# A change to a kernel

A Trainium2 kernel in raw Bass. Each change is traced through the code before it is run; then its result is given, and at the end why.

## The inputs

From the reference program:

~~~python
kernel_name = 'mk_macaron_d1_jaxref_r8_33ab12'
_drawn_inputs = setup_inputs
def setup_inputs(seed: int=0):
    np.random.seed(seed)
    _w = jnp.asarray
    def _L0_attn_setup():
        import jax, jax.numpy as jnp
        import numpy as np
        B, N, D = (4, 512, 128)
        EPS = 1e-05
        key = jax.random.key(seed)
        kx, kq, kk, kv, ka, kg, ko = jax.random.split(key, 7)
        s = D ** (-0.5)
        return {'x': jax.random.normal(kx, (B, N, D), dtype=jnp.float32), 'gamma': jnp.ones((D,), dtype=jnp.float32), 'wq': jax.random.normal(kq, (D, D), dtype=jnp.float32) * s, 'wk': jax.random.normal(kk, (D, D), dtype=jnp.float32) * s, 'wv': jax.random.normal(kv, (D, D), dtype=jnp.float32) * s, 'wa': jax.random.normal(ka, (D, 2 * D), dtype=jnp.float32) * s, 'wg': jax.random.normal(kg, (D, D), dtype=jnp.float32) * s, 'wo': jax.random.normal(ko, (D, D), dtype=jnp.float32) * s}
    _L0_attn_in = _L0_attn_setup()
    def _L0_ffn_setup():
        import jax, jax.numpy as jnp
        import numpy as np
        BLOCK = 16
        _GRID = jnp.array([0.0, 0.5, 1.0, 1.5, 2.0, 3.0, 4.0, 6.0], dtype=jnp.float32)
        _MID = jnp.array([0.25, 0.75, 1.25, 1.75, 2.5, 3.5, 5.0], dtype=jnp.float32)
        def fp4_quant_dequant(x):
            shape = x.shape
            xb = x.reshape(shape[:-1] + (shape[-1] // BLOCK, BLOCK))
            scale = jnp.max(jnp.abs(xb), axis=-1, keepdims=True) / 6.0
            scale = jnp.maximum(scale, jnp.float32(1e-12))
            xn = xb / scale
            idx = jnp.searchsorted(_MID, jnp.abs(xn))
            q = _GRID[idx] * jnp.sign(xn) * scale
            return q.reshape(shape)
        def fp4_linear(x, w):
            xq = fp4_quant_dequant(x)
            wq = fp4_quant_dequant(w)
            return jnp.einsum('bsk,nk->bsn', xq, wq)
        key = jax.random.key(seed)
        k1, k2, k3, k4 = jax.random.split(key, 4)
        H, I = (128, 352)
        x = jax.random.normal(k1, (4, 512, H), dtype=jnp.float32)
        w_gate = jax.random.normal(k2, (I, H), dtype=jnp.float32) * 0.02
        w_up = jax.random.normal(k3, (I, H), dtype=jnp.float32) * 0.02
        w_down = jax.random.normal(k4, (H, I), dtype=jnp.float32) * 0.02
        return {'x': x, 'w_gate': w_gate, 'w_up': w_up, 'w_down': w_down}
    _L0_ffn_in = _L0_ffn_setup()
    _d = {'L0_attn_x': _L0_attn_in['x'], 'L0_attn_gamma': _L0_attn_in['gamma'], 'L0_attn_wq': _L0_attn_in['wq'], 'L0_attn_wk': _L0_attn_in['wk'], 'L0_attn_wv': _L0_attn_in['wv'], 'L0_attn_wa': _L0_attn_in['wa'], 'L0_attn_wg': _L0_attn_in['wg'], 'L0_attn_wo': _L0_attn_in['wo'], 'L0_ffn_w_gate': _L0_ffn_in['w_gate'], 'L0_ffn_w_up': _L0_ffn_in['w_up'], 'L0_ffn_w_down': _L0_ffn_in['w_down']}
    _x0 = _d['L0_attn_x']
    _d['L0_attn_x'] = jax.random.normal(jax.random.fold_in(jax.random.key(seed), 1), (8, 256, 128), dtype=_x0.dtype)
    del _x0
    return _d
def setup_inputs(seed=0):
    import zlib
    import numpy as np
    out = dict(_drawn_inputs(seed))
    spreads = {'L0_attn_gamma': (1.0, 0.2)}
    factors = {'L0_ffn_w_gate': 4.936, 'L0_ffn_w_up': 4.626, 'L0_ffn_w_down': 4.722}
    for name, (base, spread) in spreads.items():
        noise = np.random.default_rng([zlib.crc32(name.encode()), seed]).standard_normal(out[name].shape)
        drawn = base * np.exp(spread * noise) if base else spread * noise
        out[name] = jnp.asarray(drawn.astype(out[name].dtype))
    for name, factor in factors.items():
        out[name] = (out[name] * factor).astype(out[name].dtype)
    return out
~~~

## The kernel

This version passes the check below. Parts that the changes do not touch are left out, as marked.

~~~python
from contextlib import ExitStack
import concourse.bass as bass
import numpy as np
from concourse import mybir
ALU = mybir.AluOpType
ACT = mybir.ActivationFunctionType
AX = mybir.AxisListType
F32 = mybir.dt.float32
BF16 = mybir.dt.bfloat16
I32 = mybir.dt.int32
P = 128
BANK = 512
BLOCK = 16
EPS = 1e-5
SIXTH = float(np.float32(1.0 / 6.0))
SCALE_MIN = 1e-12
TIE_DOWN = 1.0 + 2.0 ** -22
SQUARE_SCALE = float(2.0 ** 11 / np.sqrt(6.0))
FOURTH_SCALE = 2 * SQUARE_SCALE
# ... lines 20 to 22 left out
def wait(eng, sem, value):
    if isinstance(value, int) and value <= 0:
        return
    eng.wait_ge(sem, value)
def macaron(nc, x, gamma, wq, wk, wv, wa, wg, wo, w_gate, w_up, w_down, out):
    B, N, D = x.shape
    I = w_gate.shape[0]
    assert D == P and N == 2 * P
    TILES = B * N // P
    PAIRS = TILES // 2
    PD = 2 * D
    PI = 2 * I
    QC = PD + PI
    QB = QC // BLOCK
    CH = [(c, min(P, I - c)) for c in range(0, I, P)]
    NCH = len(CH)
    GU_COLS = 2 * NCH * D
    W_COLS = GU_COLS + I
    REST = CH[-1][1]
    LOADS = 4
    TL = TILES // LOADS
    CHUNK = BANK
    CHUNKS = B * N // CHUNK
    CHUNK_TILES = CHUNK // P
    AHEAD = 4
    BATCHES = (((0, 1), (1, 1), (2, 2)), ((0, 2), (2, 2)))
    FIRST_ROUND = (0, len(BATCHES[0]) + PAIRS)
# ... lines 50 to 52 left out
    with ExitStack() as ctx:
        def sb(name, shape, dt=F32):
            return ctx.enter_context(nc.sbuf_tensor(name, shape, dt))
        def sem(name):
            return ctx.enter_context(nc.semaphore(name))
        psum = ctx.enter_context(nc.psum_tensor("psum", [P, 8, BANK], F32))
        x_tok = sb("x_tok", [P, TILES, D])
        ident = sb("ident", [P, P])
        minus_half = sb("minus_half", [P, TILES])
# ... lines 62 to 71 left out
        gate_T = sb("gate_T", [P, I])
        up_T = sb("up_T", [P, I])
        down_T = sb("down_T", [P, NCH, D])
        gamma_col = sb("gamma_col", [P, 1])
        gamma_s = sb("gamma_s", [P, 1])
        proj_raw = sb("proj_raw", [P, 6, D])
# ... lines 78 to 92 stand in the diff
        q_fp4 = sb("q_fp4", [P, 2, QC])
        pre_T = sb("pre_T", [P, AHEAD, PD])
# ... lines 95 to 101 stand in the diff
        gate = sb("gate", [P, 2, N])
        q_gate = sb("q_gate", [P, L])
        kv = sb("kv", [P, L])
# ... lines 105 to 113 left out
        a_norm = tangent
        y_out = kv
        GATE, UP, TT, SQ, DN = 0, 1, 3, 5, 7
# ... lines 117 to 120 left out
        A_XT = 5
        LOW, HIGH = (3, 4, 0, 1), (5, 6, 2, 7)
        OUT = HIGH
        x_in = [sem(f"x_in{n}") for n in range(LOADS)]
# ... lines 125 to 131 left out
        ident_ready = sem("ident_ready")
# ... lines 133 to 139 left out
        w_valued = sem("w_valued")
# ... lines 141 to 143 left out
        w_fp4ed = sem("w_fp4ed")
        w_turned = sem("w_turned")
        w_ready = sem("w_ready")
# ... lines 147 to 149 left out
        pair_stated = sem("pair_stated")
        pair_varied = sem("pair_varied")
        norm_squared = sem("norm_squared")
        mean_turned = sem("mean_turned")
        norm_ready = sem("norm_ready")
        x_normed = sem("x_normed")
        q_amaxed = sem("q_amaxed")
        q_scaled = sem("q_scaled")
# ... lines 158 to 161 left out
        q_rounded = sem("q_rounded")
        q_fp4ed = sem("q_fp4ed")
        q_turned = sem("q_turned")
# ... lines 165 to 171 left out
        a_normed = sem("a_normed")
        a_turned = sem("a_turned")
        a_T_ready = sem("a_T_ready")
        projected = sem("projected")
# ... lines 176 to 215 left out
        def round_of(f, s):
            return FIRST_ROUND[f] + len(BATCHES[f]) + s
# ... lines 218 to 223 left out
        def q_slot(f, s):
            return (len(BATCHES[f]) + s) % 2
# ... lines 226 to 229 left out
        def spread(ap, n):
            return ap.unsqueeze(2).to_broadcast([P, n, BLOCK])
        block = ctx.enter_context(nc.Block())
        @block.sync
        def _(sp):
# ... lines 235 to 245 left out
            for i in range(PAIRS):
                sp.wait_ge(ffn_added, pair_of(1, i) + 1)
                sp.dma_start(out_v[:, 2 * i:2 * i + 2, :], x_tok[:, 2 * i:2 * i + 2, :]).then_inc(out_done, 16)
            sp.wait_ge(out_done, 16 * PAIRS)
        @block.tensor
        def _(pe):
            def turn_batch(f, b):
                q, (first, n) = batch(f, b), BATCHES[f][b]
                pe.wait_ge(q_fp4ed, q + 1)
                wait(pe, q_T_ready, q)
                if f > 0:
                    pe.wait_ge(y_ready, b + 1)
                for k in range(2 * n):
                    mm = nc.tensor.transpose(psum[:, TT + b % 2, k * P:(k + 1) * P], q_fp4[:, b % 2, k * D:(k + 1) * D],
                                             ident[:, :])
# ... lines 261 to 274 stand in the diff
                                                 q_fp4[:, slot, PD + t * I + at:PD + t * I + at + n], ident[:, :])
                mm.then_inc(q_turned, 1)
            def x_T(j, t):
                if j < AHEAD:
                    return pre_T[:, j, t * P:(t + 1) * P]
                return xh_T[:, j % 2, t, NCH, :]
            def gate_mm(f, j, t):
                if t == 0:
                    pe.wait_ge(q_T_ready, round_of_x(f, j) + 1)
                    if f > 0 and j == 0:
                        pe.wait_ge(y_ready, 3)
                wait(pe, silu_ready, 2 * pair_of(f, j) + t)
                nc.tensor.matmul(psum[:, GATE, 0:I], x_T(j, t), gate_T[:, :], start=True, stop=True).then_inc(gate_done, 1)
            def up_mm(f, j):
                wait(pe, hid_ready, pair_of(f, j))
                if f > 0 and j == 0:
                    pe.wait_ge(y_ready, 4)
                    pe.wait_ge(attn_added, 3)
                for t in range(2):
                    mm = nc.tensor.matmul(psum[:, UP + t, 0:I], x_T(j, t), up_T[:, :], start=True, stop=True)
                mm.then_inc(up_done, 1)
            def down_mm(f, s):
                pe.wait_ge(q_T_ready, round_of(f, s) + 1)
                wait(pe, ffn_added, pair_of(f, s))
                if f > 0 and s == 0:
                    pe.wait_ge(attn_added, 4)
                for t in range(2):
                    for c, (at, n) in enumerate(CH):
                        mm = nc.tensor.matmul(psum[:, DN, t * D:(t + 1) * D], xh_T[0:n, s % 2, t, c, :], down_T[0:n, c, :],
                                              start=(c == 0), stop=(c == NCH - 1))
                mm.then_inc(down_ready, 1)
            def turn_down_weights():
                pe.wait_ge(w_fp4ed, 2)
                for c, (at, n) in enumerate(CH):
                    mm = nc.tensor.transpose(psum[0:n, DN, c * P:(c + 1) * P],
                                             w_raw[:, GU_COLS + at:GU_COLS + at + n], ident[:, :])
# ... lines 311 to 316 stand in the diff
                    mm = nc.tensor.transpose(psum[:, A_XT, t * P:(t + 1) * P], a_norm[:, at:at + D], ident[:, :])
                mm.then_inc(a_turned, 1)
            def project(i):
                slot = i % 2
                pe.wait_ge(a_T_ready, i + 1)
                if i == 0:
                    pe.wait_ge(proj_ready, 1)
                    pe.wait_ge(hid_ready, PAIRS)
# ... lines 325 to 339 stand in the diff
                pe.wait_ge(scanned, 2 * c + 2)
                for t in range(CHUNK_TILES):
                    at = c * CHUNK + t * P
                    mm = nc.tensor.matmul(psum[:, OUT[c], t * D:(t + 1) * D], y_out[:, at:at + P], wo_sb[:, :],
# ... lines 344 to 398 stand in the diff
            project_out(0)
            project_out(1)
            turn_batch(1, 0)
            project_out(2)
            gate_mm(1, 0, 0)
            project_out(3)
            gate_mm(1, 0, 1)
            up_mm(1, 0)
            gate_mm(1, 1, 0)
            gate_mm(1, 1, 1)
# ... lines 409 to 416 stand in the diff
        @block.scalar
        def _(act):
# ... lines 419 to 427 stand in the diff
                               ).then_inc(w_ready, 1)
                nc.scalar.copy(down_T[0:REST, NCH - 1, :], psum[0:REST, DN, (NCH - 1) * P:NCH * P]).then_inc(w_ready, 1)
            def norm_x(f, j, slot, at):
                act.wait_ge(norm_ready, norm_count(f, j))
                for t in range(2):
                    tile = 2 * j + t
                    nc.scalar.activation(q_in[:, slot, at + t * D:at + (t + 1) * D], x_tok[:, tile, :], ACT.Identity,
                                         scale=norm_scale[:, tile:tile + 1], bias=norm_shift[:, tile:tile + 1]
                                         ).then_inc(x_normed, 1)
            def square_batch(f, b):
                q, n = batch(f, b), BATCHES[f][b][1] * PD
                act.wait_ge(q_valued, q + 1)
                wait(act, q_rounded, q - 1)
                if f > 0:
                    act.wait_ge(attn_added, b + 1)
                nc.scalar.activation(sq_ps[:, b % 2 * CHUNK:b % 2 * CHUNK + n], q_val[:, b % 2, 0:n], ACT.Square,
                                     scale=FOURTH_SCALE).then_inc(q_squared, 1)
            def square(f, s):
                q, (lo, hi) = round_of(f, s), cols_of(s)
                act.wait_ge(q_valued, q + 1)
                act.wait_ge(q_rounded, q)
                nc.scalar.activation(sq_ps[:, lo:hi], q_val[:, q_slot(f, s), lo:hi], ACT.Square,
                                     scale=FOURTH_SCALE).then_inc(q_squared, 1)
            def copy_batch(f, b):
                first, n = BATCHES[f][b]
                act.wait_ge(q_turned, batch(f, b) + 1)
                nc.scalar.copy(pre_T[:, first:first + n, :].rearrange("p j n -> p (j n)"), psum[:, TT + b % 2, 0:n * PD]
                               ).then_inc(q_T_ready, 1)
            def copy(f, s):
                act.wait_ge(q_turned, round_of(f, s) + 1)
                n = NCH + 1 if s + AHEAD < PAIRS else NCH
                nc.scalar.copy(xh_T[:, s % 2, :, 0:n, :].rearrange("p t c k -> p t (c k)"), psum[:, TT:TT + 2, 0:n * P]
                               ).then_inc(q_T_ready, 1)
            def silu_gate(f, j, t):
# ... lines 462 to 484 stand in the diff
                wait(act, kv_ready, i - 1)
                wait(act, q_gate_ready, i - 1)
                wait(act, radius2_ready, i - 1)
                nc.scalar.copy(qk[:, slot, :, :].rearrange("p h n -> p (h n)"), psum[:, A_QK[slot], :]).then_inc(qk_copied, 1)
                nc.scalar.activation(a_sq[:, slot, :, :].rearrange("p h n -> p (h n)"), psum[:, A_RI[slot], :],
                                     ACT.Square).then_inc(a_squared, 1)
                nc.scalar.activation(gate[:, slot, :], psum[:, A_VG[slot], N:2 * N], ACT.Silu).then_inc(gate_ready, 1)
            def norm_later(f, s):
# ... lines 493 to 509 stand in the diff
            act.dma_start(w_raw[:, GU_COLS:W_COLS], w_down).then_inc(wd_in, 16)
            act.wait_ge(warm_zero, 1)
            nc.scalar.activation(warm[:, :], warm[:, :], ACT.Silu)
            norm_x(0, 0, 0, 0)
# ... lines 514 to 559 stand in the diff
                act.wait_ge(radius2_ready, 2 * c + 2)
                nc.scalar.activation(psum[:, HIGH[c], :], radius[:, c * CHUNK:(c + 1) * CHUNK], ACT.Sqrt
                                     ).then_inc(radius_ready, 1)
            act.wait_ge(consts, 4)
            for c in range(CHUNKS):
                at = slice(c * CHUNK, (c + 1) * CHUNK)
                act.wait_ge(denom_ready, c + 1)
                nc.scalar.activation(psum[:, LOW[c], :], denom[:, at], ACT.Ln, bias=tiny[:, 0:1]).then_inc(log_ready, 1)
            for c in range(CHUNKS):
                act.wait_ge(log_ready, c + 1)
                nc.scalar.activation(psum[:, LOW[c], :], psum[:, LOW[c], :], ACT.Exp, scale=-1.0).then_inc(recip_ready, 1)
            for c in range(CHUNKS):
# ... lines 572 to 574 left out
                nc.scalar.activation(low, tangent[:, at], ACT.Arctan, scale=-2.0).then_inc(atan_ready, 1)
# ... lines 576 to 578 left out
                nc.scalar.activation(low, low, ACT.Copy, scale=float(1.0 / np.pi)).then_inc(turn_ready, 1)
            nc.scalar.activation(warm[:, :], half_pi[:, :], ACT.Silu)
            for c in range(CHUNKS):
# ... lines 582 to 584 left out
                nc.scalar.activation(sine[:, at], turns[:, at], ACT.Sin, scale=float(2 * np.pi)).then_inc(sin_ready, 1)
                act.wait_ge(abs_ready, c + 1)
                nc.scalar.activation(psum[:, LOW[c], :], cosine[:, at], ACT.Sin, scale=float(-2 * np.pi),
                                     bias=half_pi[:, 0:1]).then_inc(cos_ready, 1)
            norm_x(1, 0, 0, 0)
            norm_x(1, 1, 0, PD)
            square_batch(1, 0)
            copy_batch(1, 0)
            norm_x(1, 2, 1, 0)
# ... lines 594 to 611 stand in the diff
        @block.gpsimd
        def _(pool):
            def layer_norm_scale(f, c):
                n = CHUNK_TILES
                at = slice(c * n, (c + 1) * n)
                turned = f * CHUNKS + c + 1
                count = turned + f * PAIRS
                pool.wait_ge(varied, turned * n)
                nc.gpsimd.tensor_scalar(norm_sq[:, at], mean_var[:, at, 1], EPS, None, ALU.add).then_inc(norm_squared, 1)
# ... lines 621 to 627 stand in the diff
            def value(q, slot, lo, hi):
                n = (hi - lo) // BLOCK
                pool.wait_ge(q_inverse, q + 1)
                nc.gpsimd.tensor_tensor(blocks(q_val[:, slot, lo:hi]), blocks(q_in[:, slot, lo:hi]),
                                        spread(q_inv[:, slot, lo // BLOCK:hi // BLOCK], n), ALU.mult).then_inc(q_valued, 1)
# ... lines 633 to 655 stand in the diff
            def fp4_batch(f, b):
                fp4(batch(f, b), b % 2, 0, BATCHES[f][b][1] * PD)
            def ffn_step(f, d):
                if d < PAIRS:
                    value(round_of(f, d), q_slot(f, d), *cols_of(d))
                if 1 <= d <= PAIRS:
                    fp4(round_of(f, d - 1), q_slot(f, d - 1), *cols_of(d - 1))
                if f == 0 and 4 <= d:
                    attn_norm_scale(d - 4)
            nc.gpsimd.memset(warm[:, :], 0.0).then_inc(warm_zero, 1)
            nc.gpsimd.memset(ident[:, :], 0.0).then_inc(ident_zero, 1)
            nc.gpsimd.memset(minus_half[:, :], -0.5).then_inc(consts, 1)
# ... lines 668 to 671 left out
            nc.gpsimd.affine_select(out=ident[:, :], in_=ident[:, :], compare_op=ALU.not_equal, fill=1.0,
                                    base=0, pattern=[[-1, P]], channel_multiplier=1).then_inc(ident_ready, 1)
            pool.wait_ge(consts, 1)
# ... lines 675 to 694 stand in the diff
                                        ).then_inc(radius2_ready, 1)
                pool.wait_ge(qk_copied, i + 1)
# ... lines 697 to 707 stand in the diff
                pool.wait_ge(tangent_ready, c + 1)
                nc.gpsimd.tensor_tensor(y_half[:, at], kv[:, at], sine[:, at], ALU.mult).then_inc(kv_sined, 1)
            def sine_back(c):
                at = slice(c * CHUNK, (c + 1) * CHUNK)
                pool.wait_ge(scanned, 2 * c + 1)
                nc.gpsimd.tensor_tensor(y_half[:, at], sine[:, at], tangent[:, at], ALU.mult).then_inc(sin_back, 1)
# ... lines 714 to 719 left out
            layer_norm_scale(1, 0)
            sine_back(2)
            sine_back(3)
# ... lines 723 to 734 stand in the diff
            nc.vector.memset(psum[REST:P, TT:TT + 2, (NCH - 1) * P:NCH * P], 0.0).then_inc(h_pad, 1)
            nc.vector.memset(w_raw[REST:P, (NCH - 1) * D:NCH * D], 0.0).then_inc(w_pad, 1)
            nc.vector.memset(w_raw[REST:P, (2 * NCH - 1) * D:2 * NCH * D], 0.0).then_inc(w_pad, 1)
            def chunk_stats(f, c):
                done = f * CHUNKS + c
                wait(dve, varied, done * CHUNK_TILES)
                for t in range(CHUNK_TILES):
                    nc.vector.bn_stats(stats[:, t, :], x_tok[:, c * CHUNK_TILES + t, :]).then_inc(stated, 1)
                for t in range(CHUNK_TILES):
                    dve.wait_ge(stated, done * CHUNK_TILES + t + 1)
                    nc.vector.bn_aggr(mean_var[:, c * CHUNK_TILES + t, :], stats[:, t, :]).then_inc(varied, 1)
# ... lines 746 to 749 left out
            def round_subtract(out, sq, magic):
                return nc.vector.scalar_tensor_tensor(out=out, in0=sq, scalar=magic, in1=out, op0=ALU.add, op1=ALU.subtract)
            def scales(q, slot, lo, hi):
                a, b = lo // BLOCK, hi // BLOCK
                if lo < PD:
# ... lines 755 to 764 stand in the diff
            scales.x_tiles = {}
            for f in range(2):
                for b, (first, n) in enumerate(BATCHES[f]):
                    scales.x_tiles[batch(f, b)] = 2 * pair_of(f, first + n)
                for s in range(PAIRS - AHEAD):
                    scales.x_tiles[round_of(f, s)] = 2 * pair_of(f, s + AHEAD + 1)
            def rounding(q, slot, lo, hi, sq):
                dve.wait_ge(q_squared, q + 1)
                wait(dve, q_fp4ed, q - 1)
                round_add(q_round[:, slot, lo:hi], sq, q_val[:, slot, lo:hi], MAGIC / 4).then_inc(q_added, 1)
                dve.wait_ge(q_added, q + 1)
                round_subtract(q_round[:, slot, lo:hi], sq, MAGIC / 4).then_inc(q_rounded, 1)
            def batch_scales(f, b):
                scales(batch(f, b), b % 2, 0, BATCHES[f][b][1] * PD)
            def batch_rounding(f, b):
                n = BATCHES[f][b][1] * PD
                rounding(batch(f, b), b % 2, 0, n, sq_ps[:, b % 2 * CHUNK:b % 2 * CHUNK + n])
            def hidden(f, j):
                dve.wait_ge(silu_ready, 2 * pair_of(f, j) + 2)
                dve.wait_ge(up_done, pair_of(f, j) + 1)
                nc.vector.tensor_tensor(q_in[:, q_slot(f, j), PD:QC].rearrange("p (t n) -> p t n", t=2), silu[:, j % 2, :, :], up_ps,
                                        ALU.mult).then_inc(hid_ready, 1)
# ... lines 787 to 791 left out
            def attn_stats(i):
                dve.wait_ge(ffn_added, i + 1)
                for t in range(2):
# ... lines 795 to 803 stand in the diff
                    leave(f, d - 3)
                if 1 <= d <= PAIRS:
                    lo, hi = cols_of(d - 1)
# ... lines 807 to 816 stand in the diff
                def w_amax_scale():
                    block_amax(amax, w).then_inc(w_amaxed, 1)
                    dve.wait_ge(w_amaxed, n)
                    nc.vector.tensor_scalar(nscale, amax, -SIXTH, -SCALE_MIN, ALU.mult, ALU.min).then_inc(w_scaled, 1)
# ... lines 821 to 824 left out
                def w_value():
                    dve.wait_ge(w_inverse, n)
                    nc.vector.tensor_tensor(blocks(w), blocks(w), spread(inv, bb - ba), ALU.mult).then_inc(w_valued, 1)
# ... lines 828 to 833 left out
                def w_fp4():
                    dve.wait_ge(w_rounded, n)
# ... lines 836 to 841 stand in the diff
                nc.vector.tensor_scalar(side[:, at], psum[:, A_RI[slot], 0:N], 0.0, 0.5, ALU.is_ge, ALU.subtract
                                        ).then_inc(side_ready, 1)
                dve.wait_ge(side_ready, i + 1)
                nc.vector.tensor_tensor(real_abs[:, at], side[:, at], psum[:, A_RI[slot], 0:N], ALU.mult
# ... lines 846 to 851 left out
            w_amax_scale, w_value, w_add, w_subtract, w_fp4 = weights(1, 0, GU_COLS)
            dve.wait_ge(x_in[0], 16)
            chunk_stats(0, 0)
            dve.wait_ge(w_in, 16 * 4)
# ... lines 856 to 894 stand in the diff
            for c in range(CHUNKS):
                at = slice(c * CHUNK, (c + 1) * CHUNK)
                dve.wait_ge(radius_ready, c + 1)
                nc.vector.scalar_tensor_tensor(out=denom[:, at], in0=real_abs[:, at], scalar=2.0, in1=psum[:, HIGH[c], :],
                                               op0=ALU.mult, op1=ALU.add).then_inc(denom_ready, 1)
            for c in range(CHUNKS):
# ... lines 901 to 903 left out
                nc.vector.tensor_tensor(denom[:, at], denom[:, at], low, ALU.mult).then_inc(product_ready, 1)
                dve.wait_ge(product_ready, c + 1)
                nc.vector.tensor_tensor(low, y_half[:, at], low, ALU.mult).then_inc(t0_ready, 1)
                dve.wait_ge(t0_ready, c + 1)
                nc.vector.scalar_tensor_tensor(out=tangent[:, at], in0=denom[:, at], scalar=2.0, in1=low,
                                               op0=ALU.subtract, op1=ALU.mult).then_inc(tangent_ready, 1)
# ... lines 910 to 972 left out
            batch_rounding(1, 0)
            recombine(2)
            recombine(3)
# ... lines 976 to 985 stand in the diff
_OUTS = [((8, 256, 128), "float32")]
def kernel(**inputs):
# ... lines 988 to 1003 left out
~~~

## The check

Each version is built for the chip and then run in the instruction-level simulator with its race detector on. The run must end, and the outputs must be finite and agree with the reference within bounds. A version can fail by a data race, a semaphore race, a deadlock, NaN or inf, wrong values, a read of memory that it has not written, or a refusal by the build. The simulator fills memory that was never written with NaN and refuses most reads of bytes that still belong to an earlier tile.

## Change 1, to the kernel above

~~~diff
--- before.py
+++ after.py
@@ -78,15 +78,16 @@
         proj_w = sb("proj_w", [P, 6, D])
         wo_sb = sb("wo_sb", [P, D])
         stats = sb("stats", [P, CHUNK_TILES, 6])
-        pair_mean_var = sb("pair_mean_var", [P, PAIRS, 2, 2])
-        pair_sq = sb("pair_sq", [P, PAIRS, 2])
+        pair_mean_var = sb("pair_mean_var", [P, 2, 2, 2])
+        pair_sq = sb("pair_sq", [P, 2, 2])
+        mean = sb("mean", [P, TILES])
         mean_var = sb("mean_var", [P, TILES, 2])
         norm_sq = sb("norm_sq", [P, TILES])
         norm_shift = sb("norm_shift", [P, TILES])
         norm_scale = sb("norm_scale", [P, TILES])
         q_in = sb("q_in", [P, 2, QC])
         q_amax = sb("q_amax", [P, 2, QB])
-        q_nscale = sb("q_nscale", [P, 3, QB])
+        q_nscale = sb("q_nscale", [P, 2, QB])
         q_inv = sb("q_inv", [P, 2, QB])
         q_val = sb("q_val", [P, 2, QC])
         q_round = sb("q_round", [P, 2, QC])
@@ -95,7 +96,7 @@
         xh_T = sb("xh_T", [P, 2, 2, NCH + 1, P])
         silu = sb("silu", [P, 2, 2, I])
         L = B * N
-        a_T = sb("a_T", [P, AHEAD, PD])
+        a_T = sb("a_T", [P, 2, PD])
         a_sq = sb("a_sq", [P, 2, 2, N])
         real_abs = sb("real_abs", [P, L])
         qk = sb("qk", [P, 2, 2, N])
@@ -261,14 +262,10 @@
                 mm.then_inc(q_turned, 1)
             def turn(f, s):
                 q, slot = round_of(f, s), q_slot(f, s)
-                carried = s + AHEAD - PAIRS
                 pe.wait_ge(q_fp4ed, q + 1)
                 pe.wait_ge(q_T_ready, q)
-                if f == 0 and carried >= 0:
-                    pe.wait_ge(a_normed, 2 * carried + 2)
-                    wait(pe, a_T_ready, carried)
                 for t in range(2):
-                    if f == 0 or carried < 0:
+                    if s + AHEAD < PAIRS:
                         nc.tensor.transpose(psum[:, TT + t, NCH * P:(NCH + 1) * P], q_fp4[:, slot, t * D:(t + 1) * D], ident[:, :])
                     for c, (at, n) in enumerate(CH):
                         mm = nc.tensor.transpose(psum[0:n, TT + t, c * P:(c + 1) * P],
@@ -311,6 +308,8 @@
                 mm.then_inc(w_turned, 1)
             def turn_a(i):
                 pe.wait_ge(a_normed, 2 * i + 2)
+                if i == 0:
+                    pe.wait_ge(q_rounded, FIRST_ROUND[1])
                 wait(pe, a_T_ready, i)
                 for t in range(2):
                     at = (2 * i + t) * D
@@ -325,15 +324,13 @@
                     pe.wait_ge(silu_ready, 2 * PAIRS)
                 if i == 1:
                     pe.wait_ge(q_T_ready, FIRST_ROUND[1])
-                    pe.wait_ge(a_T_ready, AHEAD)
-                    pe.wait_ge(q_rounded, FIRST_ROUND[1])
                 wait(pe, a_squared, i - 1)
                 wait(pe, y_half_ready, i - 1)
                 wait(pe, gate_ready, i - 1)
                 wait(pe, kv_ready, i - 1)
                 for bank, half, w in ((A_RI, 0, 0), (A_RI, 1, 1), (A_QK, 0, 2), (A_QK, 1, 3), (A_VG, 0, 4), (A_VG, 1, 5)):
                     mm = nc.tensor.matmul(psum[:, bank[slot], half * N:(half + 1) * N], proj_w[:, w, :],
-                                          a_T[:, i % AHEAD, :], start=True, stop=True)
+                                          a_T[:, slot, :], start=True, stop=True)
                 mm.then_inc(projected, 1)
             def project_out(c):
                 pe.wait_ge(y_ready, c + 1)
@@ -344,55 +341,48 @@
                                           start=True, stop=True)
                 mm.then_inc(attn_out, 1)
             def ffn_step(f, s):
-                if s + 3 < PAIRS:
-                    up_mm(f, s + 3)
+                if f == 0 and s == PAIRS - 1:
+                    turn_a(0)
                 turn(f, s)
+                if f == 0 and s == PAIRS - 1:
+                    project(0)
                 if s + 3 < PAIRS:
                     gate_mm(f, s + 3, 1)
+                    up_mm(f, s + 3)
                 down_mm(f, s)
                 if s + 4 < PAIRS:
                     gate_mm(f, s + 4, 0)
-            def turn_weights(m):
+            pe.wait_ge(ident_ready, 1)
+            pe.wait_ge(w_fp4ed, 1)
+            for m in range(2):
                 for c, (at, n) in enumerate(CH):
                     mm = nc.tensor.transpose(psum[:, (GATE, UP)[m], at:at + n],
                                              w_raw[0:n, (m * NCH + c) * D:(m * NCH + c + 1) * D], ident[0:n, 0:n])
                 mm.then_inc(w_turned, 1)
-            pe.wait_ge(ident_ready, 1)
-            pe.wait_ge(w_valued, 1)
-            for n in range(36):
-                nc.tensor.transpose(psum[:, DN, 0:P], ident[:, :], ident[:, :])
-            pe.wait_ge(w_fp4ed, 1)
-            turn_weights(0)
             pe.wait_ge(h_pad, 1)
             turn_batch(0, 0)
-            turn_weights(1)
-            pe.wait_ge(w_ready, 1)
+            pe.wait_ge(w_ready, 2)
             gate_mm(0, 0, 0)
-            pe.wait_ge(w_ready, 2)
+            gate_mm(0, 0, 1)
             up_mm(0, 0)
             turn_batch(0, 1)
-            gate_mm(0, 0, 1)
+            turn_down_weights()
             gate_mm(0, 1, 0)
             gate_mm(0, 1, 1)
             up_mm(0, 1)
             turn_batch(0, 2)
-            turn_down_weights()
             gate_mm(0, 2, 0)
+            gate_mm(0, 2, 1)
             up_mm(0, 2)
-            gate_mm(0, 2, 1)
             gate_mm(0, 3, 0)
             pe.wait_ge(w_ready, 4)
-            for s in range(PAIRS - 2):
+            for s in range(PAIRS):
                 ffn_step(0, s)
-            project(0)
-            turn(0, PAIRS - 2)
-            turn(0, PAIRS - 1)
-            down_mm(0, PAIRS - 2)
-            down_mm(0, PAIRS - 1)
+            turn_a(1)
             for i in range(1, PAIRS):
+                if i + 1 < PAIRS:
+                    turn_a(i + 1)
                 project(i)
-                if i + 3 < PAIRS:
-                    turn_a(i + 3)
             pe.wait_ge(kv_ready, PAIRS)
             pe.wait_ge(gate_ready, PAIRS)
             pe.wait_ge(qk_copied, PAIRS)
@@ -409,8 +399,8 @@
             up_mm(1, 1)
             turn_batch(1, 1)
             gate_mm(1, 2, 0)
+            gate_mm(1, 2, 1)
             up_mm(1, 2)
-            gate_mm(1, 2, 1)
             gate_mm(1, 3, 0)
             for s in range(PAIRS):
                 ffn_step(1, s)
@@ -419,9 +409,11 @@
             def square_weights(n, a, b):
                 act.wait_ge(w_valued, n)
                 nc.scalar.activation(w_sq[:, a:b], w_raw[:, a:b], ACT.Square, scale=SQUARE_SCALE).then_inc(w_squared, 1)
-            def turned_weights(m):
-                act.wait_ge(w_turned, m + 1)
-                nc.scalar.copy((gate_T, up_T)[m][:, :], psum[:, (GATE, UP)[m], 0:I]).then_inc(w_ready, 1)
+            def turned_weights():
+                act.wait_ge(w_turned, 1)
+                nc.scalar.copy(gate_T[:, :], psum[:, GATE, 0:I]).then_inc(w_ready, 1)
+                act.wait_ge(w_turned, 2)
+                nc.scalar.copy(up_T[:, :], psum[:, UP, 0:I]).then_inc(w_ready, 1)
             def down_weights():
                 act.wait_ge(w_turned, 3)
                 nc.scalar.copy(down_T[:, 0:NCH - 1, :], psum[:, DN, 0:(NCH - 1) * P].rearrange("p (c n) -> p c n", n=D)
@@ -462,23 +454,10 @@
                 act.wait_ge(gate_done, 2 * pair_of(f, j) + t + 1)
                 wait(act, hid_ready, pair_of(f, j) - 1)
                 nc.scalar.activation(silu[:, j % 2, t, :], psum[:, GATE, 0:I], ACT.Silu).then_inc(silu_ready, 1)
-            def norm_a(i):
-                act.wait_ge(norm_ready, 2 * (CHUNKS + i + 1))
-                slot = q_slot(0, PAIRS - AHEAD + i)
-                for t in range(2):
-                    tile = 2 * i + t
-                    out = q_fp4[:, slot, t * D:(t + 1) * D] if i < AHEAD else a_norm[:, tile * D:(tile + 1) * D]
-                    nc.scalar.activation(out, x_tok[:, tile, :], ACT.Identity, scale=norm_scale[:, tile:tile + 1],
-                                         bias=norm_shift[:, tile:tile + 1]).then_inc(a_normed, 1)
             def copy_a(i):
-                if i < AHEAD:
-                    act.wait_ge(q_turned, round_of(0, PAIRS - AHEAD + i) + 1)
-                    turned = psum[:, TT:TT + 2, NCH * P:(NCH + 1) * P]
-                else:
-                    act.wait_ge(a_turned, i - AHEAD + 1)
-                    wait(act, projected, i - AHEAD + 1)
-                    turned = psum[:, A_XT, 0:PD].rearrange("p (t k) -> p t k", t=2)
-                nc.scalar.copy(a_T[:, i % AHEAD, :].rearrange("p (t k) -> p t k", t=2), turned).then_inc(a_T_ready, 1)
+                act.wait_ge(a_turned, i + 1)
+                wait(act, projected, i - 1)
+                nc.scalar.copy(a_T[:, i % 2, :], psum[:, A_XT, 0:PD]).then_inc(a_T_ready, 1)
             def take(i):
                 slot = i % 2
                 act.wait_ge(projected, i + 1)
@@ -493,17 +472,16 @@
                 if s + AHEAD < PAIRS:
                     norm_x(f, s + AHEAD, q_slot(f, s), 0)
             def ffn_step(f, s):
+                if f == 0 and s == PAIRS - 1:
+                    copy_a(0)
                 copy(f, s)
-                if f == 0 and s + AHEAD >= PAIRS:
-                    copy_a(s + AHEAD - PAIRS)
                 if s + 3 < PAIRS:
                     silu_gate(f, s + 3, 1)
+                if s + 2 < PAIRS:
+                    square(f, s + 2)
+                norm_later(f, s + 4)
                 if s + 4 < PAIRS:
                     silu_gate(f, s + 4, 0)
-                if f == 0 and 0 <= s + AHEAD + 1 - PAIRS < AHEAD:
-                    norm_a(s + AHEAD + 1 - PAIRS)
-                if s + 2 < PAIRS:
-                    square(f, s + 2)
             act.dma_start(w_raw[:, 0:(NCH - 1) * D].rearrange("p (c k) -> p c k", k=D),
                           w_gate[0:(NCH - 1) * P, :].rearrange("(c p) k -> p c k", p=P)).then_inc(w_in, 16)
             act.dma_start(w_raw[0:REST, (NCH - 1) * D:NCH * D], w_gate[(NCH - 1) * P:I, :]).then_inc(w_in, 16)
@@ -514,46 +492,37 @@
             norm_x(0, 1, 1, 0)
             square_weights(1, 0, GU_COLS)
             square_batch(0, 0)
+            turned_weights()
+            copy_batch(0, 0)
             square_batch(0, 1)
+            silu_gate(0, 0, 0)
+            silu_gate(0, 0, 1)
+            copy_batch(0, 1)
+            square_weights(2, GU_COLS, W_COLS)
             norm_x(0, 2, 0, 0)
             norm_x(0, 3, 0, PD)
-            turned_weights(0)
-            copy_batch(0, 0)
-            turned_weights(1)
-            silu_gate(0, 0, 0)
-            copy_batch(0, 1)
-            silu_gate(0, 0, 1)
+            down_weights()
+            square_batch(0, 2)
+            silu_gate(0, 1, 0)
+            silu_gate(0, 1, 1)
+            copy_batch(0, 2)
             norm_later(0, 0)
-            silu_gate(0, 1, 0)
-            square_batch(0, 2)
-            square_weights(2, GU_COLS, W_COLS)
-            silu_gate(0, 1, 1)
             norm_later(0, 1)
             square(0, 0)
-            copy_batch(0, 2)
             silu_gate(0, 2, 0)
-            down_weights()
             silu_gate(0, 2, 1)
             norm_later(0, 2)
+            square(0, 1)
             silu_gate(0, 3, 0)
-            square(0, 1)
             norm_later(0, 3)
-            for s in range(PAIRS - 2):
+            for s in range(PAIRS):
                 ffn_step(0, s)
-            norm_a(3)
-            copy(0, PAIRS - 2)
-            copy_a(2)
             take(0)
-            copy(0, PAIRS - 1)
-            copy_a(3)
-            norm_a(4)
-            norm_a(5)
+            copy_a(1)
             for i in range(1, PAIRS):
+                if i + 1 < PAIRS:
+                    copy_a(i + 1)
                 take(i)
-                if i + 3 < PAIRS:
-                    copy_a(i + 3)
-                if i + 5 < PAIRS:
-                    norm_a(i + 5)
             act.wait_ge(kv_ready, PAIRS)
             act.wait_ge(ffn_added, PAIRS)
             for c in range(CHUNKS):
@@ -594,18 +563,18 @@
             norm_x(1, 3, 1, PD)
             silu_gate(1, 0, 0)
             silu_gate(1, 0, 1)
+            norm_later(1, 0)
             square_batch(1, 1)
             silu_gate(1, 1, 0)
             silu_gate(1, 1, 1)
-            norm_later(1, 0)
             copy_batch(1, 1)
             norm_later(1, 1)
+            square(1, 0)
             silu_gate(1, 2, 0)
-            square(1, 0)
             silu_gate(1, 2, 1)
             norm_later(1, 2)
+            square(1, 1)
             silu_gate(1, 3, 0)
-            square(1, 1)
             norm_later(1, 3)
             for s in range(PAIRS):
                 ffn_step(1, s)
@@ -621,7 +590,7 @@
                 nc.gpsimd.tensor_scalar(norm_shift[:, at], mean_var[:, at, 0], -1.0, None, ALU.mult).then_inc(mean_turned, 1)
                 pool.wait_ge(norm_squared, count)
                 nc.gpsimd.tensor_tensor(norm_scale[:, at], norm_sq[:, at], minus_half[:, 0:n], ALU.pow).then_inc(norm_ready, 1)
-                pool.wait_ge(mean_turned, count)
+                pool.wait_ge(mean_turned, turned)
                 pool.wait_ge(norm_ready, 2 * count - 1)
                 nc.gpsimd.tensor_tensor(norm_shift[:, at], norm_shift[:, at], norm_scale[:, at], ALU.mult
                                         ).then_inc(norm_ready, 1)
@@ -633,23 +602,17 @@
             def fp4(q, slot, lo, hi):
                 n = (hi - lo) // BLOCK
                 pool.wait_ge(q_rounded, q + 1)
-                pool.wait_ge(q_scaled, 2 * q + 2)
                 wait(pool, q_turned, q - 1)
                 nc.gpsimd.tensor_tensor(blocks(q_fp4[:, slot, lo:hi]), blocks(q_round[:, slot, lo:hi]),
-                                        spread(q_nscale[:, q % 3, lo // BLOCK:hi // BLOCK], n), ALU.mult).then_inc(q_fp4ed, 1)
+                                        spread(q_nscale[:, slot, lo // BLOCK:hi // BLOCK], n), ALU.mult).then_inc(q_fp4ed, 1)
             def attn_norm_scale(i):
-                at = slice(2 * i, 2 * i + 2)
+                at, slot = slice(2 * i, 2 * i + 2), i % 2
                 pool.wait_ge(pair_varied, 2 * i + 2)
-                nc.gpsimd.tensor_scalar(pair_sq[:, i, :], pair_mean_var[:, i, :, 1], D + EPS, EPS * EPS,
+                nc.gpsimd.tensor_scalar(pair_sq[:, slot, :], pair_mean_var[:, slot, :, 1], D + EPS, EPS * EPS,
                                         ALU.mult, ALU.add).then_inc(norm_squared, 1)
-                nc.gpsimd.tensor_scalar(norm_shift[:, at], pair_mean_var[:, i, :, 0], -1.0, None, ALU.mult
-                                        ).then_inc(mean_turned, 1)
+                nc.gpsimd.tensor_copy(mean[:, at], pair_mean_var[:, slot, :, 0]).then_inc(norm_ready, 1)
                 pool.wait_ge(norm_squared, CHUNKS + i + 1)
-                nc.gpsimd.tensor_tensor(norm_scale[:, at], pair_sq[:, i, :], minus_half[:, 0:2], ALU.pow
-                                        ).then_inc(norm_ready, 1)
-                pool.wait_ge(mean_turned, CHUNKS + i + 1)
-                pool.wait_ge(norm_ready, 2 * (CHUNKS + i) + 1)
-                nc.gpsimd.tensor_tensor(norm_shift[:, at], norm_shift[:, at], norm_scale[:, at], ALU.mult
+                nc.gpsimd.tensor_tensor(norm_scale[:, at], pair_sq[:, slot, :], minus_half[:, 0:2], ALU.pow
                                         ).then_inc(norm_ready, 1)
             def value_batch(f, b):
                 value(batch(f, b), b % 2, 0, BATCHES[f][b][1] * PD)
@@ -675,20 +638,19 @@
             layer_norm_scale(0, 0)
             value_batch(0, 0)
             value_batch(0, 1)
+            fp4_batch(0, 0)
             layer_norm_scale(0, 1)
-            fp4_batch(0, 0)
             fp4_batch(0, 1)
             pool.wait_ge(gamma_in, 16)
             nc.gpsimd.tensor_scalar(gamma_s[:, :], gamma_col[:, :], float(np.float32(np.sqrt(D))), None, ALU.mult
                                     ).then_inc(gamma_ready, 1)
-            layer_norm_scale(0, 2)
+            for c in range(2, CHUNKS):
+                layer_norm_scale(0, c)
             value_batch(0, 2)
-            ffn_step(0, 0)
             fp4_batch(0, 2)
-            layer_norm_scale(0, 3)
-            for d in range(1, PAIRS + 2):
+            for d in range(PAIRS + 4):
                 ffn_step(0, d)
-            def products(i):
+            for i in range(PAIRS):
                 at, slot = slice(i * N, (i + 1) * N), i % 2
                 pool.wait_ge(a_squared, i + 1)
                 nc.gpsimd.tensor_tensor(radius[:, at], a_sq[:, slot, 0, :], a_sq[:, slot, 1, :], ALU.add
@@ -697,11 +659,6 @@
                 pool.wait_ge(gate_ready, i + 1)
                 nc.gpsimd.tensor_tensor(q_gate[:, at], qk[:, slot, 0, :], gate[:, slot, :], ALU.mult
                                         ).then_inc(q_gate_ready, 1)
-            products(0)
-            ffn_step(0, PAIRS + 2)
-            ffn_step(0, PAIRS + 3)
-            for i in range(1, PAIRS):
-                products(i)
             def sine_kv(c):
                 at = slice(c * CHUNK, (c + 1) * CHUNK)
                 pool.wait_ge(sin_ready, c + 1)
@@ -723,12 +680,11 @@
             value_batch(1, 0)
             layer_norm_scale(1, 1)
             fp4_batch(1, 0)
+            layer_norm_scale(1, 2)
             value_batch(1, 1)
-            layer_norm_scale(1, 2)
+            layer_norm_scale(1, 3)
             fp4_batch(1, 1)
-            ffn_step(1, 0)
-            layer_norm_scale(1, 3)
-            for d in range(1, PAIRS + 1):
+            for d in range(PAIRS + 1):
                 ffn_step(1, d)
         @block.vector
         def _(dve):
@@ -755,10 +711,10 @@
                     dve.wait_ge(x_normed, scales.x_tiles[q])
                 block_amax(q_amax[:, slot, a:b], q_in[:, slot, lo:hi]).then_inc(q_amaxed, 1)
                 dve.wait_ge(q_amaxed, q + 1)
+                wait(dve, q_fp4ed, q - 1)
                 nc.vector.tensor_scalar(q_inv[:, slot, a:b], q_amax[:, slot, a:b], 4 * SIXTH * TIE_DOWN,
                                         4 * SCALE_MIN * TIE_DOWN, ALU.mult, ALU.max).then_inc(q_scaled, 1)
-                wait(dve, q_fp4ed, q - 2)
-                nc.vector.tensor_scalar(q_nscale[:, q % 3, a:b], q_amax[:, slot, a:b], -4 * SIXTH, -4 * SCALE_MIN,
+                nc.vector.tensor_scalar(q_nscale[:, slot, a:b], q_amax[:, slot, a:b], -4 * SIXTH, -4 * SCALE_MIN,
                                         ALU.mult, ALU.min).then_inc(q_scaled, 1)
                 dve.wait_ge(q_scaled, 2 * q + 1)
                 nc.vector.reciprocal(q_inv[:, slot, a:b], q_inv[:, slot, a:b]).then_inc(q_inverse, 1)
@@ -795,9 +751,10 @@
                     nc.vector.bn_stats(stats[:, t, :], x_tok[:, 2 * i + t, :]).then_inc(pair_stated, 1)
                 for t in range(2):
                     dve.wait_ge(pair_stated, 2 * i + t + 1)
-                    nc.vector.bn_aggr(pair_mean_var[:, i, t, :], stats[:, t, :]).then_inc(pair_varied, 1)
-            def after_hidden(f, d):
+                    nc.vector.bn_aggr(pair_mean_var[:, i % 2, t, :], stats[:, t, :]).then_inc(pair_varied, 1)
+            def ffn_step(f, d):
                 if d < PAIRS:
+                    hidden(f, d)
                     dve.wait_ge(hid_ready, pair_of(f, d) + 1)
                     scales(round_of(f, d), q_slot(f, d), *cols_of(d))
                 if d >= 3:
@@ -807,10 +764,6 @@
                     rounding(round_of(f, d - 1), q_slot(f, d - 1), lo, hi, sq_ps[:, lo:hi])
                 if f == 0 and d >= 3:
                     attn_stats(d - 3)
-            def ffn_step(f, d):
-                if d < PAIRS:
-                    hidden(f, d)
-                after_hidden(f, d)
             def weights(n, a, b):
                 ba, bb = a // BLOCK, b // BLOCK
                 w, amax, nscale, inv = w_raw[:, a:b], w_amax[:, ba:bb], w_nscale[:, ba:bb], w_inv[:, ba:bb]
@@ -836,6 +789,12 @@
                     nc.vector.tensor_tensor(blocks(w), blocks(w_round[:, a:b]), spread(nscale, bb - ba), ALU.mult
                                             ).then_inc(w_fp4ed, 1)
                 return w_amax_scale, w_value, w_add, w_subtract, w_fp4
+            def norm_a(i):
+                dve.wait_ge(norm_ready, 2 * (CHUNKS + i + 1))
+                for t in range(2):
+                    tile = 2 * i + t
+                    nc.vector.tensor_scalar(a_norm[:, tile * D:(tile + 1) * D], x_tok[:, tile, :], mean[:, tile:tile + 1],
+                                            norm_scale[:, tile:tile + 1], ALU.subtract, ALU.mult).then_inc(a_normed, 1)
             def from_psum(i):
                 at, slot = slice(i * N, (i + 1) * N), i % 2
                 dve.wait_ge(a_squared, i + 1)
@@ -856,39 +815,44 @@
             dve.wait_ge(w_pad, 2)
             w_amax_scale()
             w_value()
-            dve.wait_ge(x_in[1], 16)
-            chunk_stats(0, 1)
             batch_scales(0, 0)
             batch_scales(0, 1)
             w_add()
             w_subtract()
+            w_fp4()
             batch_rounding(0, 0)
-            w_fp4()
             batch_rounding(0, 1)
-            dve.wait_ge(x_in[2], 16)
-            chunk_stats(0, 2)
-            batch_scales(0, 2)
             w_amax_scale, w_value, w_add, w_subtract, w_fp4 = weights(2, GU_COLS, W_COLS)
+            dve.wait_ge(x_in[1], 16)
+            chunk_stats(0, 1)
             dve.wait_ge(wd_in, 16)
             w_amax_scale()
             w_value()
-            ffn_step(0, 0)
-            batch_rounding(0, 2)
+            for n in range(2, LOADS):
+                dve.wait_ge(x_in[n], 16)
+                chunk_stats(0, n)
             w_add()
             w_subtract()
             w_fp4()
-            dve.wait_ge(x_in[3], 16)
-            chunk_stats(0, 3)
-            ffn_step(0, 1)
+            batch_scales(0, 2)
             dve.wait_ge(gamma_ready, 1)
             dve.wait_ge(proj_in, 16 * 6)
             nc.vector.tensor_scalar(proj_w[:, :, :], proj_raw[:, :, :], gamma_s[:, 0:1], None, ALU.mult
                                     ).then_inc(proj_ready, 1)
-            for d in range(2, PAIRS + 1):
+            batch_rounding(0, 2)
+            for d in range(PAIRS):
                 ffn_step(0, d)
+            norm_a(0)
+            norm_a(1)
+            ffn_step(0, PAIRS)
+            for i in range(2, 5):
+                norm_a(i)
+            ffn_step(0, PAIRS + 1)
+            norm_a(5)
+            ffn_step(0, PAIRS + 2)
+            norm_a(6)
             from_psum(0)
-            ffn_step(0, PAIRS + 1)
-            ffn_step(0, PAIRS + 2)
+            norm_a(7)
             for i in range(1, PAIRS):
                 from_psum(i)
             dve.wait_ge(real_ready, PAIRS)
@@ -976,10 +940,8 @@
             batch_scales(1, 1)
             add_attn(2)
             batch_rounding(1, 1)
-            hidden(1, 0)
             add_attn(3)
-            after_hidden(1, 0)
-            for d in range(1, PAIRS + 3):
+            for d in range(PAIRS + 3):
                 ffn_step(1, d)
 _INS = ["L0_attn_x", "L0_attn_gamma", "L0_attn_wq", "L0_attn_wk", "L0_attn_wv", "L0_attn_wa", "L0_attn_wg", "L0_attn_wo",
         "L0_ffn_w_gate", "L0_ffn_w_up", "L0_ffn_w_down"]
~~~

### Trace

1. Hunks in order.
- Buffers: `pair_mean_var` and `pair_sq` go from PAIRS slots to 2, `mean` [P, 16] is new, `q_nscale` goes from 3 slots to 2, `a_T` from AHEAD to 2.
- PE: `turn` no longer carries attention tiles; `turn_a(0)` waits `q_rounded`; `project` indexes `a_T` by slot; `ffn_step` puts `up_mm` after `turn` and embeds `turn_a(0)` and `project(0)`; weight turns, the `w_valued` wait, the 36 dummy transposes and the tail are reordered.
- ACT: `turned_weights` is merged, `norm_a` goes, `copy_a` uses bank 5 only, and the order of squares, silus and norms changes.
- Pool: `mean_turned` count; `fp4` loses its `q_scaled` wait and uses `slot`; `attn_norm_scale` writes `mean`; the loops are reordered.
- DVE: `scales` waits `q_fp4ed` earlier; `attn_stats` writes slot `i % 2`; `norm_a` moves here; the start, the layer tail and the second layer are reordered.

2. Constants: PAIRS 8, TILES 16, CHUNKS 4, NCH 3, FIRST_ROUND (0, 11). Round of `(0, s)` is 3+s, its slot (3+s)%2. Space: `mean` adds 64 bytes while the other resized buffers shrink, so nothing grows on balance.

3. Norm counts. `layer_norm_scale(1, c)` has turned = 5+c and count = 13+c. `norm_squared` gets 4+8+4 increments, so count fits. `mean_turned` is now raised only by layer norms, and the wait became `turned`, which fits. Each attention pair gives `norm_ready` two increments (copy and pow); `norm_a(i)` waits `2 * (CHUNKS + i + 1)`, which covers both. `mean` is written by `tensor_copy(mean[:, at], ...)` before any read, and [P, 1] fp32 scalars in `tensor_scalar` are legal. Closed.

4. Start-up: is there a cycle? DVE performs `w_fp4`, roundings 0 and 1, then chunk 1 statistics, and Pool's `layer_norm_scale(0, 1)` before `fp4_batch(0, 1)` waits on the latter. That DVE line needs no batch 1 fp4. PE `turn_down_weights` waits `w_fp4ed` 2, which needs `square_weights(2, ...)` on ACT. That stands after `copy_batch(0, 1)`, whose transposes PE issued before `turn_down_weights`. Then `batch_scales(0, 2)` follows `norm_x(0, 2)` and `(0, 3)`, which need chunk 1 only. No cycle.

5. Steady state, s = 2 in layer 0. PE: `turn(2)`, `gate_mm(5, 1)`, `up_mm(5)`, `down_mm(2)`. `up_mm(5)` needs `hid_ready` 5, that is hidden 0 to 4. ACT: `copy(2)`, `silu(5, 1)`, `square(4)`. `square(4)` needs value(4), hence scales(4), which waits `q_fp4ed` >= 6, that is fp4(2). All of this is earlier work. No cycle.

6. Tail of layer 0. DVE does `norm_a(0)` and `norm_a(1)` before step 8, where rounding(7) raises `q_rounded` to 11. `turn_a(0)` needs `a_normed` 2 and `q_rounded` 11; both come before DVE needs `down_mm(7)` at step 10. Bank 5 is part of the SQ area, and the wait for 11 puts all rounding reads before the transpose. `copy_a(2)` reuses `a_T` slot 0 after `wait(act, projected, 1)`, so `project(0)` has read it. `norm_a(7)` needs `attn_norm_scale(7)` at Pool step 11, fed by `attn_stats(7)` at DVE step 10. Closed. The bank names in lines 117 to 120 are left out, so the bank choice in `project` is not judged.

7. Does `q_nscale` with two slots suffer reuse? `scales` for q waits `q_fp4ed` >= q-1, so fp4 of round q-2 has read the slot. Closed. The dropped `q_scaled` wait: `q_rounded` is raised by a later DVE instruction. The Trainium skill's VectorE page says the next operation does not start until the pipe empties, but that the gap is no data-visibility fence. For most rounds the next `scales` waits `q_scaled` 2q+3, which covers `nscale(q)` before rounding(q); rounds 1 and 10 lack that cover. It is a weak spot, left as possible.

8. `pair_mean_var[:, i % 2, t, :]`: may DVE overwrite a slot that Pool still reads? `attn_stats(2)` writes slot 0 at DVE step 5. The reads of slot 0 for pair 0 are in `attn_norm_scale(0)`, at Pool step 4, whose order is value(4), fp4(3), `attn_norm_scale(0)`.
DVE waits up to that write:
- `hidden(5)`: `silu_ready` 12, `up_done` 6. These trace to copies of round 4 and earlier.
- `scales` for q = 8: `q_fp4ed` >= 7, which is fp4(3). That stands before the reads on Pool.
- `leave(2)`: its body is left out, but it feeds `ffn_added` from `down_mm(2)`, which needs the copy of round 5 and `ffn_added` >= 2.
- rounding(4), q = 7: `q_squared` >= 8, hence value(4), also before the reads; and `q_fp4ed` >= 6.
- `attn_stats(2)`: `ffn_added` 3 and `pair_stated`, both of DVE itself.
No printed wait names `norm_squared` or `norm_ready` of pair 0. Completion of fp4(3) says nothing about a Pool instruction behind it.

9. Could another chain close it? The first Pool work behind `attn_norm_scale(0)` is value(5), which reaches DVE through square(5) and rounding(5) at step 6, one step late. The same holds for i = 3 at step 6 (pair 1 read at Pool step 5), i = 4 at step 7 and i = 5 at step 8. At step 8 `norm_a(1)` has waited only `norm_ready` 12, while pair 3 needs 16. For i = 6, `norm_a(4)` waits 18, past pair 4; for i = 7, `norm_a(5)` waits 20, past pair 5. So i = 6 and 7 are ordered, and i = 2 to 5 are not by any printed line. In the old code each pair had its own slot, so this overwrite did not arise. The reads are small and Pool usually reaches them well before DVE gets there, so the values would probably still be right.

10. `pair_sq` has two slots too, but Pool both writes and reads it, and its own wait for `norm_squared` of pair i-1 covers the pow of pair i-2, which stands before that increment on Pool. Closed.

11. Second layer. `norm_later(1, 0)` writes `q_in` slot 0 after `square_batch(1, 0)` waited for the value of that batch; `norm_later(1, 1)` follows `square_batch(1, 1)`; `norm_later(1, 2)` follows `square(1, 0)`. On Pool `layer_norm_scale(1, 3)` before `fp4_batch(1, 1)` needs the fourth add, which follows rounding 12 on DVE and needs no fp4 of batch 1. The chunk statistics there are left out. No cycle shows.

12. Weighing. No cycle was found, and counts and reuse of `a_T` and `q_nscale` close. The two-slot `pair_mean_var` has a write at DVE step 5 that no printed wait orders after Pool's reads of pair 0; it is met first and is a missing order on every schedule. The `q_scaled` wait is a lesser doubt. The forecast is a data race on `pair_mean_var`, with room for an ordering in the omitted `leave` lines.

Verdict before the run: it fails with a data race (chance of passing: 36 in 100).

### Result

The version failed with a data race.

~~~text
RaceCondition: Single-core race (core 0)
WRITE(pair_mean_var) without proper synchronization with prior op READ(pair_mean_var) which is Pool instruction #45, but this WRITE is only synchronized with Pool instructions through #44.
Prior Instruction I-1160 :  PL TensorScalarPtr wait:S[pair_varied]>=2 out=[dt.float32@pair_sq_set:[[4, 128], [1, 2]]] in=[dt.float32@pair_mean_var_set+1:[[8, 128], [2, 2]], 128.00001, 0.00000000010000000000000002] op0=AluOpType.mult reverse0=False op1=AluOpType.add reverse1=False apply_transpose=False is_tensor_scalar_addr=False is_scalar_tensor_tensor=False is_tensor_tensor_scan=False negate_second_output=False  update:S[norm_squared]++1
Current Instruction I-1607 : DVE BNStatsAggregate wait:S[pair_stated]>=5 out=[dt.float32@pair_mean_var_set:[[8, 128], [1, 2]]] in=[dt.float32@stats_set:[[24, 128], [1, 6]]]  update:S[pair_varied]++1
~~~

## Trying a fix

Step 8 found this fault. Pool instruction #45 is `attn_norm_scale(0)`'s read of `pair_mean_var`; the write waiting `pair_stated` >= 5 is `attn_stats(2)`'s first `bn_aggr`, ordered only through #44. Step 9's pairs 3 to 5 share it, so one wait in `attn_stats` serves all.

~~~diff
--- before.py
+++ after.py
@@ -750,4 +750,6 @@
                 for t in range(2):
                     nc.vector.bn_stats(stats[:, t, :], x_tok[:, 2 * i + t, :]).then_inc(pair_stated, 1)
+                if i >= 2:
+                    dve.wait_ge(norm_ready, 2 * (CHUNKS + i - 1))
                 for t in range(2):
                     dve.wait_ge(pair_stated, 2 * i + t + 1)
~~~

For pair i the count 2 * (CHUNKS + i - 1) is reached by the pow of pair i-2, behind both reads of its slot. Pool does that at step i+2, which needs DVE work only through step i+2, while the write stands at step i+3, so no cycle should form. The two-slot buffer stays. The remaining risk is a second fault hidden so far, such as the dropped `q_scaled` wait or left-out lines in the second layer. Chance of passing: 80 in 100.

The patched version passed the check.

The pass confirms that one wait on `norm_ready` closes the reuse and that no cycle forms; the patched version was not run on a chip. It is a cure that keeps both two-slot buffers. It gives up DVE's freedom to write before Pool's pow of pair i-2, though only the two reads need the order. For i = 6 and 7 it repeats `norm_a`'s waits. PAIRS slots would be another place to mend.

## Why change 1 failed

The rule, as the message shows, is that a write must be ordered after another engine's earlier read of the same bytes, here by a wait chain. A semaphore raised by an earlier Pool instruction does not prove a read behind it. Before the change, `pair_mean_var[:, i, t, :]` gave each pair its own slot. A chip would be exposed too: the Trainium skill's architecture page calls unsynchronized concurrent access by independent engines a real hazard. Wrong values there: not run.

The trace in hindsight. Step 8 decided it, naming the slot, the pair and the last covered Pool work; step 9's counts 12 against 16, 18 and 20 recount correctly.

Step 7, "rounds 1 and 10 lack that cover": rounds 2, 11, 12 and 20 lack it too, since in rounds 2, 11 and 12 the rounding precedes the next `scales`, and after round 20 no `scales` follows.

Step 7, "so fp4 of round q-2 has read the slot": this does not hold for round 11. `batch_scales(1, 0)` uses slot 0, and so does round 10, while the wait for `q_fp4ed` >= 10 proves only round 9. The reuse is closed elsewhere: `from_psum(1)` waits `a_squared` 2, which follows `project(1)`, and that waits `q_T_ready` 11, hence the fp4 of round 10.

Step 1, "are reordered": on PE the `w_valued` wait and the 36 dummy transposes are removed, not reordered. The forecast does not rest on this.

Step 8, "copies of round 4 and earlier": `silu_gate(f, s + 3, 1)` for pair 5 stands behind `copy(f, s)` with s = 2, round 5; the finding is unaffected.

The first result settles the doubt over the left-out `leave` lines: they gave no order. The dropped `q_scaled` wait is still absent from the patched version, so the check accepts it; on a chip, not run. Steps 6 and 11 left unseen lines unjudged.

To carry over. When a per-item buffer shared by two engines is cut to two slots, find the wait by which the writer of item i proves the reader of item i-2 finished; a semaphore from the reader's preceding instruction does not prove it.
